# A change to a kernel

A Trainium2 kernel in raw Bass. Each change is traced through the code before it is run; then its result is given, and at the end why.

## The inputs

The reference program's inputs, by name, type and shape:

~~~text
L0_attn_x: float32 [1, 2048, 256]
L0_attn_Wq: float32 [256, 2048]
L0_attn_Wk: float32 [256, 512]
L0_attn_Wv: float32 [256, 512]
L0_attn_Wo: float32 [2048, 256]
L0_attn_gq: float32 [128]
L0_attn_gk: float32 [128]
L0_ffn_gate_w: float32 [704, 256]
L0_ffn_up_w: float32 [704, 256]
L0_ffn_down_w: float32 [256, 704]
L0_ffn_gate_s: float32 [704]
L0_ffn_up_s: float32 [704]
L0_ffn_down_s: float32 [256]
~~~

## The kernel

This version passes the check below. Parts that the changes do not touch are left out, as marked.

~~~python
from contextlib import ExitStack
import concourse.bass as bass
from concourse import mybir
fp32 = mybir.dt.float32
fp32r = mybir.dt.float32r
bf16 = mybir.dt.bfloat16
ALU = mybir.AluOpType
ACT = mybir.ActivationFunctionType
AX = mybir.AxisListType
P = 128
ROWS = 2048
HID = 256
HEADS = 16
GROUPS = 4
GH = HEADS // GROUPS
D = 128
INTER = 704
BANK = 512
RMS_EPS = 1e-6
LN_EPS = 1e-5
MASKED = -1e30
NT = ROWS // P
CT = HID // P
QW = GH * D
MT = -(-INTER // P)
IPAD = MT * P
CHUNK = BANK
NCH = ROWS // CHUNK
TPC = CHUNK // P
PAIRS = NT // 2
WQ0, WKV0, WO0 = 0, CT * QW, CT * QW + CT * 2 * D
WCOLS = WO0 + GH * HID
def score_blocks(i):
    n = (i + 1) * P
    return [(b, min(BANK, n - b)) for b in range(0, n, BANK)]
def quarter(n, h):
    return range(n * h // GH, n * (h + 1) // GH)
def group_steps():
    steps = []
    for c in range(NT // 4):
        steps += [("kv", t) for t in range(4 * c, 4 * c + 4)]
        if c:
            steps.append(("kT", c - 1))
    steps += [("q", 0), ("kT", NT // 4 - 1), ("qT", 0)]
    product, project = None, None
    for i in range(NT + 1):
        for h in range(GH):
            if i < NT:
                steps.append(("scores", i, h))
            if i:
                for j in quarter(i, h):
                    steps.append(("pT", i - 1, j))
                    if project is not None:
                        steps.append(("wo", project))
                        project = None
                    if product is not None:
                        steps.append(("pv",) + product)
                        if product[1] == product[0]:
                            steps.append(("outT", product[0]))
                            project = product[0]
                    product = (i - 1, j)
            if h == 0 and i < NT - 1:
                steps.append(("q", i + 1))
            if h == 2 and i < NT - 1:
                steps.append(("qT", i + 1))
            steps.append(("end", i, h))
    steps += [("pv",) + product, ("outT", NT - 1), ("wo", NT - 1)]
    return steps
def scalar_steps():
    out, exps = [], []
    for step in group_steps():
        if step[0] == "scores":
            exps = [("exp",) + step[1:] + (b,) for b in range(len(score_blocks(step[1])))]
        elif step[0] in ("q", "end") and exps:
            out += exps + [step]
            exps = []
        else:
            out.append(step)
            if step[0] in ("pT", "qT", "outT") and exps:
                out.append(exps.pop(0))
    return out
def numbered(steps, kinds):
    found = [s for s in steps if s[0] in kinds]
    return {s: n for n, s in enumerate(found)}, len(found)
def block_kernel(nc, x, Wq, Wk, Wv, Wo, gq, gk, gate_w, up_w, down_w, gate_s, up_s, down_s, out):
    steps = group_steps()
    slot, slots = {}, 0
    for s in steps:
        if s[0] in ("kv", "q"):
            slot[s] = slots
            slots += 1
        elif s[0] == "scores":
            for b in range(len(score_blocks(s[1]))):
                slot[s + (b,)] = slots
                slots += 1
    tslot, tslots = numbered(steps, ("kT", "qT", "pT", "wo"))
    hslot, hslots = numbered(steps, ("kT", "qT", "pT"))
    pv, pvs = numbered(steps, ("pv",))
    assert slots % 4 == 0 and tslots % 2 == 0 and pvs % 2 == 0 and NT % 2 == 0
    long_rows = [i for i in range(NT) if len(score_blocks(i)) > 1]
    T0 = PAIRS
    T1, H1 = T0 + GROUPS * tslots, T0 + GROUPS * hslots
    WT = 3 * (MT // 2)
    T2, H2 = T1 + WT, H1 + WT
    T3 = T2 + PAIRS
    ctx = ExitStack()
    with ctx:
        def sb(name, shape, dt):
            return ctx.enter_context(nc.sbuf_tensor(name, shape, dt))
        def sem(name):
            return ctx.enter_context(nc.semaphore(name))
# ... lines 112 to 117 left out
        kT_hi = sb("kT_hi", [P, ROWS], fp32r)
        kT_lo = sb("kT_lo", [P, ROWS], fp32r)
# ... lines 120 to 123 left out
        qT_hi = sb("qT_hi", [P, 2, QW], fp32r)
        qT_lo = sb("qT_lo", [P, 2, QW], fp32r)
# ... lines 126 to 139 left out
        gain = sb("gain", [P, 1], fp32)
        k_ssq = sb("k_ssq", [P, NT], fp32)
        k_var = sb("k_var", [P, NT], fp32)
        k_rstd = sb("k_rstd", [P, NT], fp32)
        q_ssq = sb("q_ssq", [P, 2, GH], fp32)
        q_var = sb("q_var", [P, 2, GH], fp32)
        q_scale = sb("q_scale", [P, 2, GH], fp32)
        q_scale_neg = sb("q_scale_neg", [P, 2, GH], fp32)
        block_max = sb("block_max", [P, 2, GH, 4], fp32)
        scaled_max = sb("scaled_max", [P, 4], fp32)
        bias = sb("bias", [P, 2, GH], fp32)
        block_sum = sb("block_sum", [P, 2, GH, 4], fp32)
        row_sum = sb("row_sum", [P, 2, GH], fp32)
        row_inv = sb("row_inv", [P, 2, GH], fp32)
        gate_half = sb("gate_half", [P, MT], fp32)
        gate_col = sb("gate_col", [P, MT], fp32)
        up_col = sb("up_col", [P, MT], fp32)
        down_row = sb("down_row", [P, HID], fp32)
        y_part = sb("y_part", [P, 2, HID], fp32)
# ... lines 159 to 169 left out
        slot_bank = [ctx.enter_context(nc.psum_tensor(f"slot{n}", [P, BANK], fp32)) for n in range(4)]
        tslot_bank = [ctx.enter_context(nc.psum_tensor(f"tslot{n}", [P, BANK], fp32)) for n in range(2)]
        outT_bank = [ctx.enter_context(nc.psum_tensor(f"outT{n}", [P, BANK], fp32)) for n in range(2)]
# ... lines 173 to 191 left out
        slot_full = sem("slot_full")
        slot_free = sem("slot_free")
# ... lines 194 to 205 left out
        q_scale_ready = sem("q_scale_ready")
        max_done = sem("max_done")
        bias_ready = sem("bias_ready")
        sum_done = sem("sum_done")
        inv_ready = sem("inv_ready")
# ... lines 211 to 256 left out
        def _(pool):
# ... lines 258 to 266 left out
            nc.gpsimd.tensor_copy(ident_b[:, :], ident[:, :]).then_inc(consts, 1)
            def layernorm_roots(n):
                for c in range(4):
                    t = slice(4 * c, 4 * c + 4)
                    pool.wait_ge(aggr_done, n * NT + 4 * c + 4)
                    nc.gpsimd.tensor_scalar(rstd[:, t], mean_var[:, t, 1], 1.0, LN_EPS,
                                            ALU.mult, ALU.add).then_inc(var_done, 1)
                    pool.wait_ge(var_done, n * 4 + c + 1)
                    nc.gpsimd.tensor_tensor(rstd[:, t], rstd[:, t], half_neg[:, t], ALU.pow).then_inc(rstd_ready, 1)
            layernorm_roots(0)
            def wait_for(semaphore, value):
                pool.wait_ge(semaphore, value)
                pool.sem_inc(pool_waits, 1)
            def query_square(g, i):
                wait_for(slot_free, 4 + g * slots + slot[("q", i)] + 1)
                nc.gpsimd.tensor_tensor(q_sqr[:, :], q_rows[:, :], q_rows[:, :], ALU.mult).then_inc(q_sqr_done, 1)
            def query_scale(g, i):
                a = i % 2
                wait_for(q_ssq_done, g * NT + i + 1)
                nc.gpsimd.tensor_scalar(q_var[:, a, :], q_ssq[:, a, :], 1.0, D * RMS_EPS,
                                        ALU.mult, ALU.add).then_inc(q_var_done, 1)
                wait_for(q_var_done, g * NT + i + 1)
                nc.gpsimd.tensor_tensor(q_scale[:, a, :], q_var[:, a, :], half_neg[:, 0:GH], ALU.pow).then_inc(q_root_done, 1)
                wait_for(q_root_done, g * NT + i + 1)
                nc.gpsimd.tensor_scalar(q_scale_neg[:, a, :], q_scale[:, a, :], -1.0, 1.0,
                                        ALU.mult, ALU.mult).then_inc(q_scale_ready, 1)
            with pool.Fori(0, GROUPS) as g:
                for step in steps:
                    if step[0] == "kv" and step[1] % 4 == 3:
                        c = step[1] // 4
                        t = slice(4 * c, 4 * c + 4)
                        wait_for(slot_free, 4 + g * slots + slot[step] + 1)
                        nc.gpsimd.tensor_scalar(k_var[:, t], k_ssq[:, t], 1.0 / D, RMS_EPS,
                                                ALU.mult, ALU.add).then_inc(k_var_done, 1)
                        wait_for(k_var_done, g * 4 + c + 1)
                        nc.gpsimd.tensor_tensor(k_rstd[:, t], k_var[:, t], half_neg[:, t], ALU.pow).then_inc(k_rstd_ready, 1)
                        nc.gpsimd.tensor_copy(v_hi[:, 4 * c * D:(4 * c + 4) * D].rearrange("p (t d) -> p t d", d=D),
                                              kv_rows[:, t, D:2 * D]).then_inc(v_hi_done, 1)
                    elif step[0] == "q" and step[1] == 0:
                        query_square(g, 0)
                        query_scale(g, 0)
                    elif step[0] == "end" and step[1] < NT:
                        _, i, h = step
                        wait_for(inv_ready, g * NT * GH + i * GH + h + 1)
                        row = probs[i % 2][:, h, 0:(i + 1) * P]
                        nc.gpsimd.tensor_scalar(row, row, row_inv[:, i % 2, h:h + 1], 1.0,
                                                ALU.mult, ALU.mult).then_inc(probs_ready, 1)
                        if i + 1 < NT and h == 0:
                            query_square(g, i + 1)
                        if i + 1 < NT and h == 1:
                            query_scale(g, i + 1)
            layernorm_roots(1)
        @block.scalar
        def _(act):
            act.sem_inc(slot_free, 4)
            act.sem_inc(gate_read, 2)
            for dst, src in ((gain_q, gq), (gain_k, gk)):
                act.dma_start(dst[:, :], src.rearrange("(p a) -> p a", a=1)).then_inc(gains_in, 16)
            full = MT - 1
            act.wait_ge(pads_ready, 2)
            for dst, src in ((gate_col, gate_s), (up_col, up_s)):
                act.dma_start(dst[:, 0:full], src[0:full * P].rearrange("(m p) -> p m", p=P),
                              allow_slow_non_contiguous=True).then_inc(ff_scales_in, 16)
                act.dma_start(dst[0:INTER - full * P, full:MT],
                              src[full * P:INTER].rearrange("(p a) -> p a", a=1)).then_inc(ff_scales_in, 16)
            act.dma_start(down_row[:, :], down_s.partition_broadcast(P)).then_inc(ff_scales_in, 16)
            def layernorm_hi(tbase, hbase):
                for r in range(PAIRS):
                    act.wait_ge(t_full, tbase + r + 1)
                    nc.scalar.activation(normT_hi[:, :, 2 * r * P:2 * (r + 1) * P],
                                         tslot_bank[(tbase + r) % 2][:, :].rearrange("p (c n) -> p c n", c=CT),
                                         ACT.Copy).then_inc(t_hi, 1)
            layernorm_hi(0, 0)
            with act.Fori(0, GROUPS) as g:
                act.wait_ge(w_in, 64 * g + 64)
                act.wait_ge(t_full, T0 + g * tslots)
                for a, b in ((WKV0, WO0), (WQ0, WKV0), (WO0, WCOLS)):
                    nc.scalar.activation(w_hi[:, a:b], w_raw[:, a:b], ACT.Copy).then_inc(w_hi_done, 1)
                for step in scalar_steps():
                    if step[0] == "kv":
                        t = step[1]
                        src = slot_bank[slot[step] % 4]
                        act.wait_ge(slot_full, g * slots + slot[step] + 1)
                        nc.scalar.activation(squares[:, t, :], src[:, 0:D], ACT.Square, accum_out=k_ssq[:, t:t + 1])
                        nc.scalar.activation(kv_rows[:, t, :], src[:, 0:2 * D], ACT.Copy).then_inc(slot_free, 1)
                    elif step[0] == "kT":
                        c = step[1]
                        act.wait_ge(t_full, T0 + g * tslots + tslot[step] + 1)
                        nc.scalar.activation(kT_hi[:, c * BANK:(c + 1) * BANK], tslot_bank[tslot[step] % 2][:, :],
                                             ACT.Copy, scale=gain[:, 0:1]).then_inc(t_hi, 1)
                    elif step[0] == "q":
                        act.wait_ge(slot_full, g * slots + slot[step] + 1)
                        nc.scalar.activation(q_rows[:, :], slot_bank[slot[step] % 4][:, :], ACT.Copy).then_inc(slot_free, 1)
                    elif step[0] == "qT":
                        act.wait_ge(t_full, T0 + g * tslots + tslot[step] + 1)
                        nc.scalar.activation(qT_hi[:, step[1] % 2, :], tslot_bank[tslot[step] % 2][:, :],
                                             ACT.Copy).then_inc(t_hi, 1)
                    elif step[0] == "exp":
                        _, i, h, b = step
                        start, width = score_blocks(i)[b]
                        s = slot[("scores", i, h, b)]
                        if b == 0:
                            act.wait_ge(bias_ready, g * NT * GH + i * GH + h + 1)
                        nc.scalar.activation(probs[i % 2][:, h, start:start + width], slot_bank[s % 4][:, 0:width], ACT.Exp,
                                             bias=bias[:, i % 2, h:h + 1], scale=q_scale[:, i % 2, h:h + 1],
                                             accum_out=block_sum[:, i % 2, h, b:b + 1]).then_inc(slot_free, 1)
                    elif step[0] == "pT":
                        n = pv[("pv",) + step[1:]]
                        act.wait_ge(t_full, T0 + g * tslots + tslot[step] + 1)
                        act.wait_ge(pv_done, g * pvs + n + 1)
                        nc.scalar.activation(pT_hi[:, n % 2, :], tslot_bank[tslot[step] % 2][:, :], ACT.Copy).then_inc(t_hi, 1)
                    elif step[0] == "outT":
                        i = step[1]
                        act.wait_ge(pv_done, 2 + g * pvs + pv[("pv", i, i)] + 1)
                        nc.scalar.activation(outT_hi[:, :], outT_bank[i % 2][:, :], ACT.Copy).then_inc(out_hi, 1)
            for n in range(WT):
# ... lines 383 to 407 left out
        def _(dve):
# ... lines 409 to 414 left out
            nc.vector.memset(up_col[:, :], 0.0).then_inc(pads_ready, 1)
            def layernorm_rows(n, arrived):
                for c in range(4):
                    arrived(c)
# ... lines 419 to 423 left out
                for c in range(4):
                    dve.wait_ge(rstd_ready, n * 4 + c + 1)
                    for t in range(4 * c, 4 * c + 4):
                        nc.vector.tensor_scalar(rows[:, t, :], x1[:, t * HID:(t + 1) * HID], mean_var[:, t, 0:1],
                                                rstd[:, t:t + 1], ALU.subtract, ALU.mult).then_inc(norm_ready, 1)
            def layernorm_lo(tbase, hbase):
                for r in range(PAIRS):
                    dve.wait_ge(t_hi, hbase + r + 1)
                    cols = slice(2 * r * P, 2 * (r + 1) * P)
                    nc.vector.tensor_tensor(normT_lo[:, :, cols],
                                            tslot_bank[(tbase + r) % 2][:, :].rearrange("p (c n) -> p c n", c=CT),
                                            normT_hi[:, :, cols].bitcast(fp32), ALU.subtract).then_inc(t_free, 1)
            layernorm_rows(0, lambda c: dve.wait_ge(x_in[c], 16))
            layernorm_lo(0, 0)
            dve.wait_ge(gains_in, 16 * 2)
            nc.vector.tensor_tensor(gain[:, :], gain_q[:, :], gain_k[:, :], ALU.mult).then_inc(gains_ready, 1)
            def query_sums(g, i):
                dve.wait_ge(q_sqr_done, g * NT + i + 1)
                nc.vector.reduce_sum(q_ssq[:, i % 2, :], q_sqr[:, :].rearrange("p (h d) -> p h d", d=D),
                                     AX.X).then_inc(q_ssq_done, 1)
            with dve.Fori(0, GROUPS) as g:
                for n, (a, b) in enumerate(((WKV0, WO0), (WQ0, WKV0), (WO0, WCOLS))):
                    dve.wait_ge(w_hi_done, 3 * g + n + 1)
                    nc.vector.tensor_tensor(w_lo[:, a:b], w_raw[:, a:b], w_hi[:, a:b].bitcast(fp32),
                                            ALU.subtract).then_inc(w_split, 1)
                for step in steps:
                    if step[0] == "kv" and step[1] % 4 == 3:
                        c = step[1] // 4
                        dve.wait_ge(k_rstd_ready, 4 * g + c + 1)
                        for t in range(4 * c, 4 * c + 4):
                            nc.vector.tensor_scalar(kv_rows[:, t, 0:D], kv_rows[:, t, 0:D], k_rstd[:, t:t + 1], None,
                                                    ALU.mult).then_inc(k_normed, 1)
                        dve.wait_ge(v_hi_done, 4 * g + c + 1)
                        cols = slice(4 * c * D, (4 * c + 4) * D)
# ... lines 458 to 461 left out
                    elif step[0] == "kT":
                        c = step[1]
                        dve.wait_ge(t_hi, T0 + g * hslots + hslot[step] + 1)
                        nc.vector.scalar_tensor_tensor(out=kT_lo[:, c * BANK:(c + 1) * BANK],
                                                       in0=tslot_bank[tslot[step] % 2][:, :], scalar=gain[:, 0:1],
                                                       in1=kT_hi[:, c * BANK:(c + 1) * BANK].bitcast(fp32),
                                                       op0=ALU.mult, op1=ALU.subtract).then_inc(t_free, 1)
                    elif step[0] == "qT":
                        a = step[1] % 2
                        dve.wait_ge(t_hi, T0 + g * hslots + hslot[step] + 1)
                        nc.vector.tensor_tensor(qT_lo[:, a, :], tslot_bank[tslot[step] % 2][:, :],
                                                qT_hi[:, a, :].bitcast(fp32), ALU.subtract).then_inc(t_free, 1)
                    elif step[0] == "scores":
                        _, i, h = step
                        a = i % 2
                        blocks = score_blocks(i)
                        for b, (start, width) in enumerate(blocks):
                            s = slot[step + (b,)]
                            dve.wait_ge(slot_full, g * slots + s + 1)
                            nc.vector.tensor_reduce(block_max[:, a, h, b:b + 1], slot_bank[s % 4][:, 0:width],
                                                    AX.X, ALU.max).then_inc(max_done, 1)
                        if h == 0:
                            dve.wait_ge(q_scale_ready, g * NT + i + 1)
                        done = sum(GH * len(score_blocks(u)) for u in range(i)) + (h + 1) * len(blocks)
                        dve.wait_ge(max_done, g * (slots - 2 * NT) + done)
                        nc.vector.tensor_scalar(scaled_max[:, 0:len(blocks)], block_max[:, a, h, 0:len(blocks)],
                                                q_scale_neg[:, a, h:h + 1], None, ALU.mult, ALU.min,
                                                accum_out=bias[:, a, h:h + 1]).then_inc(bias_ready, 1)
                    elif step[0] == "pT":
                        n = pv[("pv",) + step[1:]]
                        dve.wait_ge(t_hi, T0 + g * hslots + hslot[step] + 1)
                        nc.vector.tensor_tensor(pT_lo[:, n % 2, :], tslot_bank[tslot[step] % 2][:, :],
                                                pT_hi[:, n % 2, :].bitcast(fp32), ALU.subtract).then_inc(t_free, 1)
                    elif step[0] == "outT":
                        i = step[1]
                        dve.wait_ge(out_hi, g * NT + i + 1)
                        nc.vector.tensor_tensor(outT_lo[:, :], outT_bank[i % 2][:, :], outT_hi[:, :].bitcast(fp32),
                                                ALU.subtract).then_inc(out_ready, 1)
                    elif step[0] == "wo":
                        i = step[1]
                        dve.wait_ge(t_full, T0 + g * tslots + tslot[step] + 1)
                        cols = slice(i * HID, (i + 1) * HID)
                        nc.vector.tensor_tensor(x1[:, cols], tslot_bank[tslot[step] % 2][:, 0:HID], x1[:, cols],
                                                ALU.add).then_inc(t_free, 1)
                    elif step[0] == "end" and step[1] < NT:
                        _, i, h = step
                        a = i % 2
                        if i + 1 < NT and h == 1:
                            query_sums(g, i + 1)
                        nb = len(score_blocks(i))
                        dve.wait_ge(slot_free, 4 + g * slots + slot[("scores", i, h, nb - 1)] + 1)
                        total = block_sum[:, a, h, 0:1]
                        if nb > 1:
                            nc.vector.reduce_sum(row_sum[:, a, h:h + 1], block_sum[:, a, h, 0:nb], AX.X).then_inc(sum_done, 1)
                            dve.wait_ge(sum_done, g * GH * len(long_rows) + GH * long_rows.index(i) + h + 1)
                            total = row_sum[:, a, h:h + 1]
                        nc.vector.reciprocal(row_inv[:, a, h:h + 1], total).then_inc(inv_ready, 1)
                    elif step == ("q", 0):
                        query_sums(g, 0)
            dve.wait_ge(ff_scales_in, 16 * 5)
            nc.vector.tensor_scalar(gate_half[:, :], gate_col[:, :], 0.5, None, ALU.mult).then_inc(gains_ready, 1)
            dve.wait_ge(t_free, 2 + T1)
            full = MT - 1
            nc.vector.memset(gate_raw[64:P, full, :], 0.0).then_inc(pads_ready, 1)
            nc.vector.memset(up_raw[64:P, full, :], 0.0).then_inc(pads_ready, 1)
            nc.vector.memset(down_raw[:, :, INTER:IPAD], 0.0).then_inc(pads_ready, 1)
# ... lines 528 to 541 left out
            with dve.Fori(0, NCH) as k:
                for m in range(MT):
                    a = m % 2
                    dve.wait_ge(gate_read, 2 + k * MT + m + 1)
                    nc.vector.scalar_tensor_tensor(out=ff_part[:, a, :], in0=ff_tanh[:, a, :], scalar=1.0,
                                                   in1=ff_gate[:, a, :], op0=ALU.add, op1=ALU.mult).then_inc(ff_part_done, 1)
                    dve.wait_ge(ff_part_done, k * MT + m + 1)
                    dve.wait_ge(up_full, k * MT + m + 1)
                    nc.vector.scalar_tensor_tensor(out=ff_hidden[:, a, :], in0=slot_bank[2 * a + 1][:, :],
                                                   scalar=up_col[:, m:m + 1], in1=ff_part[:, a, :],
                                                   op0=ALU.mult, op1=ALU.mult).then_inc(up_read, 1)
                    dve.wait_ge(ff_hi, k * MT + m + 1)
                    nc.vector.tensor_tensor(pT_lo[:, a, :], ff_hidden[:, a, :], pT_hi[:, a, :].bitcast(fp32),
                                            ALU.subtract).then_inc(ff_ready, 1)
                dve.wait_ge(down_step, 2 + k * MT + MT)
                for t in range(TPC):
                    nc.vector.tensor_tensor(y_part[:, t % 2, :], down_bank[t][:, 0:HID], down_row[:, :],
                                            ALU.mult).then_inc(down_read, 1)
                    cols = bass.ds(k * (TPC * HID) + t * HID, HID)
                    dve.wait_ge(down_read, 4 + k * TPC + t + 1)
                    nc.vector.tensor_tensor(x1[:, cols], y_part[:, t % 2, :], x1[:, cols], ALU.add).then_inc(y_ready, 1)
        @block.tensor
        def _(pe):
            pe.sem_inc(pv_done, 2)
            pe.sem_inc(down_step, 2)
            def product3(bank, hi_l, lo_l, hi_r, lo_r, start, stop, masked=None):
                for n, (l, r) in enumerate(((hi_l, hi_r), (lo_l, hi_r), (hi_l, lo_r))):
                    last = nc.tensor.matmul(bank, l, r, start=start and n == 0, stop=stop and n == 2)
                    if n == 0 and masked is not None:
                        nc.tensor.matmul(masked, ident_b[:, :], mask_b[:, :], start=False, stop=False)
                return last
            def layernorm_transpose(n, tbase):
                for r in range(PAIRS):
                    pe.wait_ge(norm_ready, n * NT + 2 * r + 2)
                    pe.wait_ge(t_free, tbase + r + 1)
                    for c in range(CT):
                        for t in range(2):
                            at = (2 * c + t) * P
                            last = nc.tensor.transpose(tslot_bank[(tbase + r) % 2][:, at:at + P],
                                                       rows[:, 2 * r + t, c * P:(c + 1) * P], ident[:, :])
                    last.then_inc(t_full, 1)
            pe.wait_ge(consts, 4)
            layernorm_transpose(0, 0)
            pe.wait_ge(t_free, 2 + T0)
            with pe.Fori(0, GROUPS) as g:
                for step in steps:
                    if step[0] in ("kv", "q"):
                        t = step[1]
                        if t == 0:
                            pe.wait_ge(w_split, 3 * g + (2 if step[0] == "kv" else 3))
                        pe.wait_ge(slot_free, g * slots + slot[step] + 1)
                        at, width = (WKV0, 2 * D) if step[0] == "kv" else (WQ0, QW)
                        for c in range(CT):
                            w = slice(at + c * width, at + (c + 1) * width)
                            last = product3(slot_bank[slot[step] % 4][:, 0:width],
                                            normT_hi[:, c, t * P:(t + 1) * P], normT_lo[:, c, t * P:(t + 1) * P],
                                            w_hi[:, w], w_lo[:, w], start=(c == 0), stop=(c == CT - 1))
                        last.then_inc(slot_full, 1)
                    elif step[0] in ("kT", "qT", "pT"):
                        if step[0] == "kT":
                            pe.wait_ge(k_normed, g * NT + 4 * step[1] + 4)
                            tiles = [kv_rows[:, 4 * step[1] + t, 0:D] for t in range(4)]
                        elif step[0] == "qT":
                            pe.wait_ge(slot_free, 4 + g * slots + slot[("q", step[1])] + 1)
                            tiles = [q_rows[:, h * D:(h + 1) * D] for h in range(GH)]
                        else:
                            _, i, j = step
                            if j == 0:
                                pe.wait_ge(probs_ready, g * NT * GH + (i + 1) * GH)
                            tiles = [probs[i % 2][:, h, j * P:(j + 1) * P] for h in range(GH)]
                        pe.wait_ge(t_free, T0 + g * tslots + tslot[step] + 1)
                        for n, tile in enumerate(tiles):
                            last = nc.tensor.transpose(tslot_bank[tslot[step] % 2][:, n * P:(n + 1) * P], tile, ident[:, :])
                        last.then_inc(t_full, 1)
                    elif step[0] == "scores":
                        _, i, h = step
                        if h == 0:
                            pe.wait_ge(t_free, 2 + T0 + g * tslots + tslot[("qT", i)] + 1)
                        q = slice(h * D, (h + 1) * D)
                        blocks = score_blocks(i)
                        for b, (start, width) in enumerate(blocks):
                            s = slot[step + (b,)]
                            bank = slot_bank[s % 4]
                            diagonal = b == len(blocks) - 1
                            pe.wait_ge(slot_free, g * slots + s + 1)
                            cols = slice(start, start + max(width, 2 * P))
                            last = product3(bank[:, 0:max(width, 2 * P)], qT_hi[:, i % 2, q], qT_lo[:, i % 2, q],
                                            kT_hi[:, cols], kT_lo[:, cols], start=True, stop=True,
                                            masked=bank[:, width - P:width] if diagonal else None)
                            last.then_inc(slot_full, 1)
                    elif step[0] == "pv":
                        _, i, j = step
                        n = pv[step]
                        if (i, j) == (0, 0):
                            pe.wait_ge(v_ready, 4 * g + 4)
                        if j == 0:
                            pe.wait_ge(out_ready, g * NT + i + 1)
                        pe.wait_ge(t_free, 2 + T0 + g * tslots + tslot[("pT", i, j)] + 1)
                        product3(outT_bank[i % 2][:, :], v_hi[:, j * D:(j + 1) * D], v_lo[:, j * D:(j + 1) * D],
                                 pT_hi[:, n % 2, :], pT_lo[:, n % 2, :], start=(j == 0), stop=(j == i)).then_inc(pv_done, 1)
                    elif step[0] == "wo":
                        i = step[1]
                        if i == 0:
                            pe.wait_ge(w_split, 3 * g + 4)
                        pe.wait_ge(out_ready, 2 + g * NT + i + 1)
                        pe.wait_ge(t_free, T0 + g * tslots + tslot[step] + 1)
                        for h in range(GH):
                            o = slice(h * D, (h + 1) * D)
                            w = slice(WO0 + h * HID, WO0 + (h + 1) * HID)
                            last = product3(tslot_bank[tslot[step] % 2][:, 0:HID], outT_hi[:, o], outT_lo[:, o],
                                            w_hi[:, w], w_lo[:, w], start=(h == 0), stop=(h == GH - 1))
                        last.then_inc(t_full, 1)
            pe.wait_ge(ffw_in, 16 * 5)
            pe.wait_ge(pads_ready, 5)
            for n in range(WT):
                m = n % (MT // 2)
                pe.wait_ge(t_free, T1 + n + 1)
                for a in range(2):
                    for b in range(2):
# ... lines 661 to 665 left out
                        last = nc.tensor.transpose(tslot_bank[(T1 + n) % 2][:, at:at + P], tile, ident[:, :])
                last.then_inc(t_full, 1)
            layernorm_transpose(1, T2)
            pe.wait_ge(t_free, 2 + T3)
            with pe.Fori(0, NCH) as k:
                for m in range(MT + 1):
# ... lines 672 to 694 left out
_INS = ["L0_attn_x", "L0_attn_Wq", "L0_attn_Wk", "L0_attn_Wv", "L0_attn_Wo", "L0_attn_gq", "L0_attn_gk",
        "L0_ffn_gate_w", "L0_ffn_up_w", "L0_ffn_down_w", "L0_ffn_gate_s", "L0_ffn_up_s", "L0_ffn_down_s"]
_OUT = ((1, ROWS, HID), "float32")
def kernel(**inputs):
# ... lines 699 to 704 left out
    for name in _INS:
        a = _np.ascontiguousarray(inputs[name])
        arrays[f"in_{name}_dram"] = a
        args.append(nc.dram_tensor(f"in_{name}_dram", a.shape, _mybir.dt.from_np(a.dtype), kind="ExternalInput").ap())
    args.append(nc.dram_tensor("out_dram", _OUT[0], _mybir.dt.from_np(_np.dtype(_OUT[1])), kind="ExternalOutput").ap())
# ... lines 710 to 713 left out
~~~

## The check

Each version is built for the chip and then run in the instruction-level simulator with its race detector on. The run must end, and the outputs must be finite and agree with the reference within bounds. A version can fail by a data race, a semaphore race, a deadlock, NaN or inf, wrong values, a read of memory that it has not written, or a refusal by the build. The simulator fills memory that was never written with NaN and refuses most reads of bytes that still belong to an earlier tile.

## Change 1, to the kernel above

~~~diff
--- before.py
+++ after.py
@@ -45,39 +45,59 @@
     product, project = None, None
     for i in range(NT + 1):
         for h in range(GH):
-            if i < NT:
-                steps.append(("scores", i, h))
-            if i:
-                for j in quarter(i, h):
-                    steps.append(("pT", i - 1, j))
-                    if project is not None:
-                        steps.append(("wo", project))
-                        project = None
-                    if product is not None:
-                        steps.append(("pv",) + product)
-                        if product[1] == product[0]:
-                            steps.append(("outT", product[0]))
-                            project = product[0]
-                    product = (i - 1, j)
+            scores = [("score", i, h, b) for b in range(len(score_blocks(i)))] if i < NT else []
+            tiles = quarter(i, h) if i else []
+            for n, j in enumerate(tiles):
+                steps.append(("pT", i - 1, j))
+                steps += [s for s in scores if min((0, 1, 1, 2)[s[3]], len(tiles) - 1) == n]
+                if project is not None:
+                    steps.append(("wo", project))
+                    project = None
+                if product is not None:
+                    steps.append(("pv",) + product)
+                    if product[1] == product[0]:
+                        steps.append(("outT", product[0]))
+                        project = product[0]
+                product = (i - 1, j)
+            if not len(tiles):
+                steps += scores
             if h == 0 and i < NT - 1:
                 steps.append(("q", i + 1))
+            if h == 1 and i < NT - 1:
+                steps.append(("q_sums", i + 1))
             if h == 2 and i < NT - 1:
                 steps.append(("qT", i + 1))
             steps.append(("end", i, h))
     steps += [("pv",) + product, ("outT", NT - 1), ("wo", NT - 1)]
     return steps
-def scalar_steps():
-    out, exps = [], []
+def scalar_steps(slot):
+    out, due = [], []
+    def read(ready):
+        while due and ready(due[0]):
+            out.append(due.pop(0))
+    row = []
     for step in group_steps():
-        if step[0] == "scores":
-            exps = [("exp",) + step[1:] + (b,) for b in range(len(score_blocks(step[1])))]
-        elif step[0] in ("q", "end") and exps:
-            out += exps + [step]
-            exps = []
+        kind = step[0]
+        if step in slot:
+            read(lambda r: slot[r] <= slot[step] - 4)
+        if kind == "kv":
+            out.append(step)
+        elif kind == "q":
+            due.append(step)
+        elif kind == "score":
+            row.append(step)
+            if step[3] == len(score_blocks(step[1])) - 1:
+                due += row
+                row = []
         else:
+            if kind == "pT" and step[2] == 0:
+                read(lambda r: r[0] == "score" and r[1] <= step[1] or r[0] == "q" and r[1] <= step[1] + 1)
+            if kind == "qT":
+                read(lambda r: ("q", step[1]) in due)
             out.append(step)
-            if step[0] in ("pT", "qT", "outT") and exps:
-                out.append(exps.pop(0))
+            if kind in ("pT", "qT", "outT") and due:
+                out.append(due.pop(0))
+    assert not due
     return out
 def numbered(steps, kinds):
     found = [s for s in steps if s[0] in kinds]
@@ -86,13 +106,9 @@
     steps = group_steps()
     slot, slots = {}, 0
     for s in steps:
-        if s[0] in ("kv", "q"):
+        if s[0] in ("kv", "q", "score"):
             slot[s] = slots
             slots += 1
-        elif s[0] == "scores":
-            for b in range(len(score_blocks(s[1]))):
-                slot[s + (b,)] = slots
-                slots += 1
     tslot, tslots = numbered(steps, ("kT", "qT", "pT", "wo"))
     hslot, hslots = numbered(steps, ("kT", "qT", "pT"))
     pv, pvs = numbered(steps, ("pv",))
@@ -146,7 +162,7 @@
         q_scale = sb("q_scale", [P, 2, GH], fp32)
         q_scale_neg = sb("q_scale_neg", [P, 2, GH], fp32)
         block_max = sb("block_max", [P, 2, GH, 4], fp32)
-        scaled_max = sb("scaled_max", [P, 4], fp32)
+        scaled_max = sb("scaled_max", [P, 2, GH, 4], fp32)
         bias = sb("bias", [P, 2, GH], fp32)
         block_sum = sb("block_sum", [P, 2, GH, 4], fp32)
         row_sum = sb("row_sum", [P, 2, GH], fp32)
@@ -307,12 +323,12 @@
                         query_scale(g, 0)
                     elif step[0] == "end" and step[1] < NT:
                         _, i, h = step
+                        if i + 1 < NT and h == 0:
+                            query_square(g, i + 1)
                         wait_for(inv_ready, g * NT * GH + i * GH + h + 1)
                         row = probs[i % 2][:, h, 0:(i + 1) * P]
                         nc.gpsimd.tensor_scalar(row, row, row_inv[:, i % 2, h:h + 1], 1.0,
                                                 ALU.mult, ALU.mult).then_inc(probs_ready, 1)
-                        if i + 1 < NT and h == 0:
-                            query_square(g, i + 1)
                         if i + 1 < NT and h == 1:
                             query_scale(g, i + 1)
             layernorm_roots(1)
@@ -342,7 +358,7 @@
                 act.wait_ge(t_full, T0 + g * tslots)
                 for a, b in ((WKV0, WO0), (WQ0, WKV0), (WO0, WCOLS)):
                     nc.scalar.activation(w_hi[:, a:b], w_raw[:, a:b], ACT.Copy).then_inc(w_hi_done, 1)
-                for step in scalar_steps():
+                for step in scalar_steps(slot):
                     if step[0] == "kv":
                         t = step[1]
                         src = slot_bank[slot[step] % 4]
@@ -361,10 +377,10 @@
                         act.wait_ge(t_full, T0 + g * tslots + tslot[step] + 1)
                         nc.scalar.activation(qT_hi[:, step[1] % 2, :], tslot_bank[tslot[step] % 2][:, :],
                                              ACT.Copy).then_inc(t_hi, 1)
-                    elif step[0] == "exp":
+                    elif step[0] == "score":
                         _, i, h, b = step
                         start, width = score_blocks(i)[b]
-                        s = slot[("scores", i, h, b)]
+                        s = slot[step]
                         if b == 0:
                             act.wait_ge(bias_ready, g * NT * GH + i * GH + h + 1)
                         nc.scalar.activation(probs[i % 2][:, h, start:start + width], slot_bank[s % 4][:, 0:width], ACT.Exp,
@@ -441,6 +457,16 @@
                 dve.wait_ge(q_sqr_done, g * NT + i + 1)
                 nc.vector.reduce_sum(q_ssq[:, i % 2, :], q_sqr[:, :].rearrange("p (h d) -> p h d", d=D),
                                      AX.X).then_inc(q_ssq_done, 1)
+            def row_inverse(g, i, h):
+                a, nb = i % 2, len(score_blocks(i))
+                dve.wait_ge(slot_free, 4 + g * slots + slot[("score", i, h, nb - 1)] + 1)
+                total = block_sum[:, a, h, 0:1]
+                if nb > 1:
+                    nc.vector.reduce_sum(row_sum[:, a, h:h + 1], block_sum[:, a, h, 0:nb], AX.X).then_inc(sum_done, 1)
+                    dve.wait_ge(sum_done, g * GH * len(long_rows) + GH * long_rows.index(i) + h + 1)
+                    total = row_sum[:, a, h:h + 1]
+                nc.vector.reciprocal(row_inv[:, a, h:h + 1], total).then_inc(inv_ready, 1)
+            rows_due = []
             with dve.Fori(0, GROUPS) as g:
                 for n, (a, b) in enumerate(((WKV0, WO0), (WQ0, WKV0), (WO0, WCOLS))):
                     dve.wait_ge(w_hi_done, 3 * g + n + 1)
@@ -471,24 +497,29 @@
                         dve.wait_ge(t_hi, T0 + g * hslots + hslot[step] + 1)
                         nc.vector.tensor_tensor(qT_lo[:, a, :], tslot_bank[tslot[step] % 2][:, :],
                                                 qT_hi[:, a, :].bitcast(fp32), ALU.subtract).then_inc(t_free, 1)
-                    elif step[0] == "scores":
-                        _, i, h = step
-                        a = i % 2
-                        blocks = score_blocks(i)
-                        for b, (start, width) in enumerate(blocks):
-                            s = slot[step + (b,)]
-                            dve.wait_ge(slot_full, g * slots + s + 1)
-                            nc.vector.tensor_reduce(block_max[:, a, h, b:b + 1], slot_bank[s % 4][:, 0:width],
-                                                    AX.X, ALU.max).then_inc(max_done, 1)
-                        if h == 0:
-                            dve.wait_ge(q_scale_ready, g * NT + i + 1)
-                        done = sum(GH * len(score_blocks(u)) for u in range(i)) + (h + 1) * len(blocks)
-                        dve.wait_ge(max_done, g * (slots - 2 * NT) + done)
-                        nc.vector.tensor_scalar(scaled_max[:, 0:len(blocks)], block_max[:, a, h, 0:len(blocks)],
-                                                q_scale_neg[:, a, h:h + 1], None, ALU.mult, ALU.min,
-                                                accum_out=bias[:, a, h:h + 1]).then_inc(bias_ready, 1)
+                    elif step[0] == "score":
+                        _, i, h, b = step
+                        a, blocks = i % 2, score_blocks(i)
+                        dve.wait_ge(slot_full, g * slots + slot[step] + 1)
+                        nc.vector.tensor_reduce(block_max[:, a, h, b:b + 1], slot_bank[slot[step] % 4][:, 0:blocks[b][1]],
+                                                AX.X, ALU.max).then_inc(max_done, 1)
+                        if b == len(blocks) - 1:
+                            if h == 0:
+                                while rows_due and rows_due[0][:2] <= (i - 1, 1):
+                                    row_inverse(g, *rows_due.pop(0))
+                                dve.wait_ge(q_scale_ready, g * NT + i + 1)
+                            done = sum(GH * len(score_blocks(u)) for u in range(i)) + (h + 1) * len(blocks)
+                            dve.wait_ge(max_done, g * (slots - 2 * NT) + done)
+                            nc.vector.tensor_scalar(scaled_max[:, a, h, 0:len(blocks)], block_max[:, a, h, 0:len(blocks)],
+                                                    q_scale_neg[:, a, h:h + 1], None, ALU.mult, ALU.min,
+                                                    accum_out=bias[:, a, h:h + 1]).then_inc(bias_ready, 1)
+                            rows_due.append((i, h))
+                        while rows_due and slot[("score",) + rows_due[0] + (len(score_blocks(rows_due[0][0])) - 1,)] <= slot[step] - 4:
+                            row_inverse(g, *rows_due.pop(0))
                     elif step[0] == "pT":
                         n = pv[("pv",) + step[1:]]
+                        while step[2] == 0 and rows_due and rows_due[0][0] <= step[1]:
+                            row_inverse(g, *rows_due.pop(0))
                         dve.wait_ge(t_hi, T0 + g * hslots + hslot[step] + 1)
                         nc.vector.tensor_tensor(pT_lo[:, n % 2, :], tslot_bank[tslot[step] % 2][:, :],
                                                 pT_hi[:, n % 2, :].bitcast(fp32), ALU.subtract).then_inc(t_free, 1)
@@ -503,19 +534,8 @@
                         cols = slice(i * HID, (i + 1) * HID)
                         nc.vector.tensor_tensor(x1[:, cols], tslot_bank[tslot[step] % 2][:, 0:HID], x1[:, cols],
                                                 ALU.add).then_inc(t_free, 1)
-                    elif step[0] == "end" and step[1] < NT:
-                        _, i, h = step
-                        a = i % 2
-                        if i + 1 < NT and h == 1:
-                            query_sums(g, i + 1)
-                        nb = len(score_blocks(i))
-                        dve.wait_ge(slot_free, 4 + g * slots + slot[("scores", i, h, nb - 1)] + 1)
-                        total = block_sum[:, a, h, 0:1]
-                        if nb > 1:
-                            nc.vector.reduce_sum(row_sum[:, a, h:h + 1], block_sum[:, a, h, 0:nb], AX.X).then_inc(sum_done, 1)
-                            dve.wait_ge(sum_done, g * GH * len(long_rows) + GH * long_rows.index(i) + h + 1)
-                            total = row_sum[:, a, h:h + 1]
-                        nc.vector.reciprocal(row_inv[:, a, h:h + 1], total).then_inc(inv_ready, 1)
+                    elif step[0] == "q_sums":
+                        query_sums(g, step[1])
                     elif step == ("q", 0):
                         query_sums(g, 0)
             dve.wait_ge(ff_scales_in, 16 * 5)
@@ -613,22 +633,19 @@
                         for n, tile in enumerate(tiles):
                             last = nc.tensor.transpose(tslot_bank[tslot[step] % 2][:, n * P:(n + 1) * P], tile, ident[:, :])
                         last.then_inc(t_full, 1)
-                    elif step[0] == "scores":
-                        _, i, h = step
-                        if h == 0:
+                    elif step[0] == "score":
+                        _, i, h, b = step
+                        start, width = score_blocks(i)[b]
+                        diagonal = start + width == (i + 1) * P
+                        if h == 0 and b == 0:
                             pe.wait_ge(t_free, 2 + T0 + g * tslots + tslot[("qT", i)] + 1)
+                        bank = slot_bank[slot[step] % 4]
                         q = slice(h * D, (h + 1) * D)
-                        blocks = score_blocks(i)
-                        for b, (start, width) in enumerate(blocks):
-                            s = slot[step + (b,)]
-                            bank = slot_bank[s % 4]
-                            diagonal = b == len(blocks) - 1
-                            pe.wait_ge(slot_free, g * slots + s + 1)
-                            cols = slice(start, start + max(width, 2 * P))
-                            last = product3(bank[:, 0:max(width, 2 * P)], qT_hi[:, i % 2, q], qT_lo[:, i % 2, q],
-                                            kT_hi[:, cols], kT_lo[:, cols], start=True, stop=True,
-                                            masked=bank[:, width - P:width] if diagonal else None)
-                            last.then_inc(slot_full, 1)
+                        cols = slice(start, start + max(width, 2 * P))
+                        pe.wait_ge(slot_free, g * slots + slot[step] + 1)
+                        product3(bank[:, 0:max(width, 2 * P)], qT_hi[:, i % 2, q], qT_lo[:, i % 2, q],
+                                 kT_hi[:, cols], kT_lo[:, cols], start=True, stop=True,
+                                 masked=bank[:, width - P:width] if diagonal else None).then_inc(slot_full, 1)
                     elif step[0] == "pv":
                         _, i, j = step
                         n = pv[step]
~~~

### Trace

1. Hunks in order.
- `group_steps`: `("scores", i, h)` becomes one `("score", i, h, b)` per block, placed between the `pT` tiles. A new `("q_sums", i + 1)` step appears at h == 1.
- `scalar_steps(slot)`: the queue `due` decides where ACT runs `q` copies and exps.
- `slot`: still one number per `kv`, `q` and score block.
- `scaled_max`: grows to `[P, 2, GH, 4]`.
- Pool: `query_square(g, i + 1)` moves ahead of the `inv_ready` wait of `end(i, 0)`.
- ACT: exp is keyed by `("score", ...)`.
- DVE: new `row_inverse` and `rows_due`; the reciprocal leaves `end`; `q_sums` becomes a step.
- PE: one `score` step per block, with the same operands.

2. Slot numbers. `kv` takes 0 to 15 and `q0` takes 16. For i = 0, `quarter(0, h)` is not used and `tiles` is `[]`, so `if not len(tiles): steps += scores` gives (0,0)=17, q1=18, (0,1)=19, (0,2)=20, (0,3)=21. For i = 1, `quarter(1, h)` is `range(h // 4, (h + 1) // 4)`, which is empty for h = 0, 1, 2 and `range(0, 1)` for h = 3. So (1,0)=22, q2=23, (1,1)=24, (1,2)=25, then `pT(0,0)`, then (1,3)=26.

3. Are any score blocks dropped when tiles are few? The filter is `min((0, 1, 1, 2)[s[3]], len(tiles) - 1) == n`. Row 12 has four blocks and three tiles per quarter, so its blocks go to n = 0, 1, 1, 2. Row 4 has two blocks and one tile per quarter; both clip to n = 0. Every block lands exactly once, in order.

4. Does ACT release slots in number order? `due` receives `q` entries and completed rows in step order. The `q` of a row comes after all the blocks of (i,0), so no `q` overtakes a pending `row`. Pops are from the front, so exps and `q` copies keep slot order. `kv` goes straight to `out` before any `due` entry exists. The counts in `slot_free` still name slots.

5. Can PE starve for a bank? PE at slot s waits `slot_free, g * slots + s + 1`, which with the initial 4 means slots through s-4 are released. `read(lambda r: slot[r] <= slot[step] - 4)` puts those releases into ACT's order before anything after step s. A row of four blocks begins at s0, and its last block needs s0 - 1, an earlier row. This wait closes on that `read`.

6. ACT around the first rows: at step 20, `due` is [17, 18, 19, 20]. `qT(1)` drains until q1 is out, giving 17, 18, then `qT(1)`, then a pop of 19. At 21 and 22 nothing more is forced; at 24 the threshold is 20 and slot 20 goes out. So (0,0), (0,1) and (0,2) can all be released by then.

7. Is q1 written over `q_rows` while still read? ACT's exp of slot 17 precedes q1 and waits `bias_ready`, which follows `q_scale_ready` for row 0 and thus `query_square(g, 0)`. The PE transposes of `qT(0)` are covered by ACT's `t_full` wait for the `qT(0)` copy. Both readers are ordered before the write.

8. `scaled_max` is per (a, h); its only printed use is the write beside `accum_out=bias[...]`. The growth is from 16 to 128 bytes per partition.

9. DVE now inverts rows in three places only: at h == 0 for rows up to `(i - 1, 1)`, when the row's last slot is `<= slot[step] - 4`, and at `pT` with `step[2] == 0`. Which Pool step needs them? `end(i, h)` runs `wait_for(inv_ready, g * NT * GH + i * GH + h + 1)`, in program order on Pool's sequencer. `query_square(g, 2)` is inside `end(1, 0)`, which follows `end(0, 3)`. So Pool reaches it only after `inv_ready` >= 4 (g = 0).

10. DVE by hand for g = 0:
- 17: `rows_due` = [(0,0)], threshold 13, nothing.
- 19: append (0,1). Then `q_sums(1)`: Pool's `query_square(g, 1)` precedes the wait in `end(0, 0)`, so `q_sqr_done` reaches 2. This one passes, thanks to the moved call.
- 20: append (0,2), threshold 16, nothing.
- 21: append (0,3), threshold 17, so (0,0) is inverted; `inv_ready` = 1.
- 22: h == 0, rows `<= (0, 1)`: (0,1) is inverted; `inv_ready` = 2. This lets Pool run `query_scale(g, 1)`, and DVE's `q_scale_ready` >= 2 is met. Append (1,0); threshold 18, nothing.
- 24: append (1,1); threshold 20, so (0,2) with slot 20 is inverted; `inv_ready` = 3. (0,3) has slot 21 > 20 and stays.
- next step: `("q_sums", 2)`.

11. What does DVE meet there? `query_sums(g, 2)` runs `dve.wait_ge(q_sqr_done, g * NT + i + 1)`, that is 3. Pool has done `query_square` for 0 and 1, so the count is 2. Pool stands at `end(0, 3)` on `inv_ready` >= 4, with 3 present. The fourth increment comes only from `row_inverse(g, 0, 3)`, whose next chance on DVE is score (1,2), after `q_sums(2)`.

12. Could another place break this circle? The `pT` drain needs `pT(0, 0)`, which by step 2 is in quarter h = 3 of i = 1, after `q_sums(2)`. `inv_ready` is incremented on one printed line, the reciprocal in `row_inverse`; `q_sqr_done` on one, in `query_square`. ACT's release of slot 21 does not help, because DVE has not reached the instruction that uses it. The engines run their own instruction streams in order and meet only through semaphores, as the Trainium skill's architecture page ("The Big Picture") states, so a wait on DVE holds everything after it there. The old code had `query_sums(g, i + 1)` inside `end(1, 1)`, after row (0,3) had been inverted at `end(0, 3)`, so the circle is new.

13. Later rows, briefly. For i = 2, `quarter(2, 1)` is `range(0, 1)`, so `pT(1, 0)` drains row 1 before `q_sums(3)`. For i = 3, `quarter(3, 1)` is also `range(0, 1)`. From i = 4 on the drain is in quarter 0. Only i = 1 has no drain in time, and it is met in the first trip of the group loop.

14. Weighing. No race showed in the steps before the stop, and the left-out part of `layernorm_rows` does not touch these semaphores in any way the printed counts depend on. The circle between DVE at `q_sums(2)` (waiting for `q_sqr_done` 3) and Pool at `end(0, 3)` (waiting for `inv_ready` 4) does not depend on timing. The forecast is that the run stops for ever in group 0, row 1.

Verdict before the run: it deadlocks (chance of passing: 3 in 100).

### Result

The version deadlocked.

~~~text
DeadlockException: Deadlock detected!
simulate(): machine quiescent with 6 timeline(s) still parked — deadlock:
  Core 0: DVE waits for PL, PL waits for DVE.
  The program has branches, so an instruction said to be still to come may never run.
  Core 0: DVE is stuck at I-2807 (TensorReduce, kernel.py:458): q_sqr_done (Sem131) is 2 and must be >= 3. PL I-243 (TensorTensor, kernel.py:298) adds 1 on each pass of its loop, and PL is stuck in that loop at I-293; 15 more instructions would add to it.
  Core 0: PL is stuck at I-293 (EventSemaphore, just before kernel.py:330): inv_ready (Sem139) is 3 and must be >= 4. DVE I-2780 (Reciprocal, kernel.py:468) adds 1 on each pass of its loop, and DVE is stuck in that loop at I-2807; 63 more instructions would add to it.
  Core 0: SP is stuck at I-8729 (FusedRegOps, just before kernel.py:252): w_split (Sem120) is 4 and must be >= 7. DVE I-2659 (TensorTensor, kernel.py:473) adds 1 on each pass of its loop, and DVE is stuck in that loop at I-2807; 2 more instructions would add to it.
  Core 0: ACT is stuck at I-8745 (FusedRegOps, just before kernel.py:393): t_full (Sem123) is 15 and must be >= 16. PE I-5127 (Matmult, kernel.py:634) adds 1 on each pass of its loop, and PE is stuck in that loop at I-5344; 188 more instructions would add to it.
  Core 0: PE is stuck at I-5344 (EventSemaphore, just before kernel.py:634): probs_ready (Sem140) is 3 and must be >= 4. PL I-268 (TensorScalarPtr, kernel.py:330) adds 1 on each pass of its loop, and PL is stuck in that loop at I-293; 63 more instructions would add to it.
~~~

## Trying a fix

Steps 10 to 12 found it: DVE parks in `query_sums(g, 2)` with `q_sqr_done` 2 of 3, Pool in `end(0, 3)` with `inv_ready` 3 of 4. A repair must invert (0,3) before that wait; the `q_sums` branch is the only place that names the dependence for every row.

~~~diff
--- before.py
+++ after.py
@@ -536,4 +536,6 @@
                                                 ALU.add).then_inc(t_free, 1)
                     elif step[0] == "q_sums":
+                        while rows_due and rows_due[0][0] < step[1] - 1:
+                            row_inverse(g, *rows_due.pop(0))
                         query_sums(g, step[1])
                     elif step == ("q", 0):
~~~

At `q_sums(2)` DVE now inverts (0,3). Its wait needs slot 21, whose exp needs only the fourth `bias_ready`, already given; ACT then reaches the copy of q2 at slot 23, so Pool can square it. For other rows the new loop finds nothing, and the increments keep their order and total. The remaining risk is a race or circle later in the group that the early stop hid, or one through left-out lines; none shows in the printed order. Chance of passing: 88 in 100.

The patched version passed the check.

The pass confirms that inverting (0,3) before `query_sums(g, 2)` breaks the circle, and that no later fault was hidden behind it in the simulator; the patched version was not run on a chip. The patch cures the fault and keeps the rest of the change. It gives up only a delay: that inverse no longer waits for score (1,2). "Must" and "the only place" are too strong: `query_sums` holds the dependence too, and for this row Pool could instead run `query_square(g, 2)` ahead of its wait in `end(0, 3)`, since the copy of q2 does not need that inverse.

## Why change 1 failed

The deciding rule comes from the code: each engine's instructions run in program order, and each of the two counts has one source, so a deferred increment must stand before every wait on its engine that needs it through another engine. Before the change `end(0, 3)` inverted its row before `end(1, 1)` called `query_sums`. As the engines meet only through semaphores, a chip would hang too (not run).

The trace in hindsight. Step 11 decided it, on the counts from step 10; both hold. Step 5's "an earlier row" is loose, since for (12, 1) slot `s0 - 1` belongs to `("q", 13)`, and the pop at `pT(11, 5)`, just before that block, puts its copy into ACT's order, so that `read` finds nothing left to do. Step 12's point that slot 21's release cannot help agrees with the result: `t_full` is 15, which counts 8 layer-norm transposes, four `kT` and `qT(0)` to `qT(2)`, so PE had gone on to `pT(0, 0)` while DVE stayed put. Step 13's claim that only i = 1 lacks a drain in time fits the pass of the patched version, whose added loop finds a row only there. Step 14 rested partly on the left-out part of `layernorm_rows`; the message counts 1 + 15 instructions that add to `q_sqr_done` and 1 + 63 that add to `inv_ready`, which are just the 16 `query_square` and 64 `row_inverse` calls, and that settles it.

To carry over. When work that increments a semaphore is deferred into a queue with drain conditions, run the first rows by hand and check that each later blocking wait on that engine does not need, through another engine's program order, an entry still in the queue.
